# A change to a kernel

A Trainium2 kernel in Tile for eight cores. Each change is traced through the code before it is run; then its result is given, and at the end why.

## The inputs

From the reference program:

~~~python
kernel_name = 'mk_macaron_d1_jaxref_r8_0da64a'
_drawn_inputs = setup_float32
def setup_float32(seed: int=0):
    np.random.seed(seed)
    _w = jnp.asarray
    def _L0_attn_setup():
        import jax, jax.numpy as jnp
        import numpy as np
        BATCH, SEQ, D_EMBED, N_HEADS, D_HEAD = (1, 256, 128, 16, 64)
        MASK_VAL = 10000000000.0
        key = jax.random.key(0)
        ks = jax.random.split(key, 5)
        s = 1.0 / np.sqrt(D_EMBED).astype(np.float32)
        return {'x': jax.random.normal(ks[0], (BATCH, SEQ, D_EMBED), jnp.float32), 'W_Q': jax.random.normal(ks[1], (N_HEADS, D_HEAD, D_EMBED), jnp.float32) * s, 'W_K': jax.random.normal(ks[2], (N_HEADS, D_HEAD, D_EMBED), jnp.float32) * s, 'W_V': jax.random.normal(ks[3], (N_HEADS, D_HEAD, D_EMBED), jnp.float32) * s, 'W_O': jax.random.normal(ks[4], (N_HEADS, D_EMBED, D_HEAD), jnp.float32) * s}
    _L0_attn_in = _L0_attn_setup()
    def _L0_ffn_setup():
        import jax, jax.numpy as jnp
        import numpy as np
        NEG_INF = jnp.float32(-1000000000.0)
        def _router(x, Wr, br, top_k=2):
            logits = jnp.einsum('bsd,de->bse', x, Wr) + br
            _, top_idx = jax.lax.top_k(logits, top_k)
            num_experts = logits.shape[-1]
            mask = jnp.any(top_idx[..., None] == jnp.arange(num_experts), axis=-2)
            sparse_logits = jnp.where(mask, logits, NEG_INF)
            weights = jax.nn.softmax(sparse_logits, axis=-1)
            return (weights, top_idx, mask)
        key = jax.random.key(0)
        ks = jax.random.split(key, 8)
        B, S, D, E, H = (4, 256, 128, 8, 512)
        sd = 1.0 / np.sqrt(D)
        sh = 1.0 / np.sqrt(H)
        x = jax.random.normal(ks[0], (B, S, D), dtype=jnp.float32)
        Wr = jax.random.normal(ks[1], (D, E), dtype=jnp.float32) * sd
        br = jnp.zeros((E,), dtype=jnp.float32)
        W1 = jax.random.normal(ks[2], (E, D, H), dtype=jnp.float32) * sd
        b1 = jnp.zeros((E, H), dtype=jnp.float32)
        W2 = jax.random.normal(ks[3], (E, H, D), dtype=jnp.float32) * sh
        b2 = jnp.zeros((E, D), dtype=jnp.float32)
        return {'x': x, 'Wr': Wr, 'br': br, 'W1': W1, 'b1': b1, 'W2': W2, 'b2': b2}
    _L0_ffn_in = _L0_ffn_setup()
    _d = {'L0_attn_x': _L0_attn_in['x'], 'L0_attn_W_Q': _L0_attn_in['W_Q'], 'L0_attn_W_K': _L0_attn_in['W_K'], 'L0_attn_W_V': _L0_attn_in['W_V'], 'L0_attn_W_O': _L0_attn_in['W_O'], 'L0_ffn_Wr': _L0_ffn_in['Wr'], 'L0_ffn_br': _L0_ffn_in['br'], 'L0_ffn_W1': _L0_ffn_in['W1'], 'L0_ffn_b1': _L0_ffn_in['b1'], 'L0_ffn_W2': _L0_ffn_in['W2'], 'L0_ffn_b2': _L0_ffn_in['b2']}
    _x0 = _d['L0_attn_x']
    _d['L0_attn_x'] = jax.random.normal(jax.random.fold_in(jax.random.key(0), 1), (8, 512, 128), dtype=_x0.dtype)
    del _x0
    return _d
def setup_float32(seed=0):
    import zlib
    import numpy as np
    out = dict(_drawn_inputs(seed))
    spreads = {'L0_ffn_br': (0.0, 0.1), 'L0_ffn_b1': (0.0, 0.1), 'L0_ffn_b2': (0.0, 0.1)}
    factors = {}
    for name, (base, spread) in spreads.items():
        noise = np.random.default_rng([zlib.crc32(name.encode()), seed]).standard_normal(out[name].shape)
        drawn = base * np.exp(spread * noise) if base else spread * noise
        out[name] = jnp.asarray(drawn.astype(out[name].dtype))
    for name, factor in factors.items():
        out[name] = (out[name] * factor).astype(out[name].dtype)
    return out
def setup_inputs():
    return {k: jnp.asarray(v).astype(jnp.bfloat16) for k, v in setup_float32(0).items()}
~~~

## The kernel

This version passes the check below.

~~~python
import concourse.bass as bass
import concourse.tile as tile
from concourse import mybir
F32 = mybir.dt.float32
BF16 = mybir.dt.bfloat16
ACTF = mybir.ActivationFunctionType
ALU = mybir.AluOpType
AX = mybir.AxisListType
NT = 4
D = 128
E = 8
HB = 4
H = 16
EPS = 1e-5
BIG = 3.0e38
MINF = -3.0e38
def input_shard_spec():
    return {"L0_attn_x": (("core_a", "core_b", "hbm"), None, None)}
class K:
    pass
def _layernorm(k, half, x, nm, split):
    nc = k.nc
    P = k.work
    st = P.tile([128, 2, 6], F32, name=f"st_{nm}{half}")
    mv = P.tile([128, 2, 2], F32, name=f"mv_{nm}{half}")
    rs = P.tile([128, 2], F32, name=f"rs_{nm}{half}")
    for j in range(2):
        nc.vector.bn_stats(out=st[:, j, :], in_=x[:, 2 * half + j, :])
    for j in range(2):
        nc.vector.bn_aggr(out=mv[:, j, :], in_=st[:, j, :])
    nc.vector.tensor_scalar(
        out=rs[:], in0=mv[:, :, 1], scalar1=EPS, scalar2=None, op0=ALU.add
    )
    nc.gpsimd.tensor_tensor(out=rs[:], in0=rs[:], in1=k.mhalf[:], op=ALU.pow)
    hi = P.tile([128, 2, D], BF16, name=f"hi_{nm}{half}")
    if not split:
        for j in range(2):
            nc.vector.tensor_scalar(
                out=hi[:, j, :], in0=x[:, 2 * half + j, :],
                scalar1=mv[:, j, 0:1], scalar2=rs[:, j : j + 1],
                op0=ALU.subtract, op1=ALU.mult,
            )
        return hi, None
    xn = P.tile([128, 2, D], F32, name=f"xn_{nm}{half}")
    lo = P.tile([128, 2, D], BF16, name=f"lo_{nm}{half}")
    for j in range(2):
        nc.vector.tensor_scalar(
            out=xn[:, j, :], in0=x[:, 2 * half + j, :],
            scalar1=mv[:, j, 0:1], scalar2=rs[:, j : j + 1],
            op0=ALU.subtract, op1=ALU.mult,
        )
    nc.gpsimd.memset(hi[:, :, D - 1 : D], 1.0)
    nc.vector.tensor_copy(out=hi[:, :, 0 : D - 1], in_=xn[:, :, 0 : D - 1])
    nc.gpsimd.tensor_tensor(
        out=lo[:, :, 0 : D - 1], in0=xn[:, :, 0 : D - 1], in1=hi[:, :, 0 : D - 1],
        op=ALU.subtract,
    )
    nc.gpsimd.tensor_copy(out=lo[:, :, D - 1 : D], in_=xn[:, :, D - 1 : D])
    return hi, lo
def _transpose_half(k, src, dst):
    nc = k.nc
    pt = k.ps_t.tile([128, 2, 128], BF16, name="pt", tag="pt")
    for j in range(2):
        nc.tensor.transpose(pt[:, j, :], src[:, j, :], k.ident[:])
    nc.vector.tensor_copy(out=dst, in_=pt[:].rearrange("p a b -> p (a b)"))
def _router(k, half, hiT, loT, nm):
    nc = k.nc
    P = k.work
    pl = k.ps_t.tile([128, 2, E], F32, name="pl", tag="pt")
    for j in range(2):
        nc.tensor.matmul(pl[:, j, :], lhsT=hiT[:, 128 * j : 128 * (j + 1)], rhs=k.wrA[:], start=True, stop=False)
        nc.tensor.matmul(pl[:, j, :], lhsT=loT[:, 128 * j : 128 * (j + 1)], rhs=k.wrB[:], start=False, stop=True)
    lg = P.tile([128, 2, 16], F32, name=f"lg_{nm}{half}")
    nc.gpsimd.memset(lg[:, :, 8:16], MINF)
    nc.vector.tensor_copy(out=lg[:, :, 0:8], in_=pl[:])
    m8 = P.tile([128, 2, 8], F32, name=f"m8_{nm}{half}")
    rep = P.tile([128, 2, 8], F32, name=f"rep_{nm}{half}")
    nc.gpsimd.memset(rep[:], MINF)
    for j in range(2):
        nc.vector.max(out=m8[:, j, :], in_=lg[:, j, :])
    nc.vector.tensor_copy(out=rep[:, :, 0:2], in_=m8[:, :, 0:2])
    lr = P.tile([128, 2, 16], F32, name=f"lr_{nm}{half}")
    for j in range(2):
        nc.vector.match_replace(out=lr[:, j, :], in_to_replace=rep[:, j, :], in_values=lg[:, j, :], imm_value=BIG)
    mk = P.tile([128, 2, 8], F32, name=f"mk_{nm}{half}")
    nc.vector.tensor_tensor(out=mk[:], in0=lr[:, :, 0:8], in1=lg[:, :, 0:8], op=ALU.not_equal)
    ex = P.tile([128, 2, 8], F32, name=f"ex_{nm}{half}")
    nc.vector.tensor_tensor(out=ex[:], in0=lg[:, :, 0:8], in1=m8[:, :, 0:1].to_broadcast([128, 2, 8]), op=ALU.subtract)
    nc.scalar.activation(out=ex[:], in_=ex[:], func=ACTF.Exp)
    nc.vector.tensor_tensor(out=ex[:], in0=ex[:], in1=mk[:], op=ALU.mult)
    sm = P.tile([128, 2], F32, name=f"sm_{nm}{half}")
    nc.vector.reduce_sum(out=sm[:], in_=ex[:], axis=AX.X)
    nc.vector.tensor_scalar(out=sm[:], in0=sm[:], scalar1=2.0, scalar2=None, op0=ALU.mult)
    nc.vector.reciprocal(out=sm[:], in_=sm[:])
    w = P.tile([128, 2, E], F32, name=f"w_{nm}{half}")
    nc.vector.tensor_tensor(out=w[:], in0=ex[:], in1=sm[:].unsqueeze(2).to_broadcast([128, 2, 8]), op=ALU.mult)
    return w
def _ffn(k, half, x, xout, nm):
    nc = k.nc
    P = k.work
    hi, lo = _layernorm(k, half, x, nm, True)
    hiT = P.tile([128, 256], BF16, name=f"hiT_{nm}{half}")
    loT = P.tile([128, 256], BF16, name=f"loT_{nm}{half}")
    _transpose_half(k, hi, hiT[:])
    _transpose_half(k, lo, loT[:])
    w = _router(k, half, hiT, loT, nm)
    wp = P.tile([128, 2, 128], BF16, name=f"wp_{nm}{half}")
    nc.gpsimd.memset(wp[:, :, E:128], 0.0)
    nc.vector.tensor_copy(out=wp[:, :, 0:E], in_=w[:])
    wT = P.tile([128, 256], BF16, name=f"wT_{nm}{half}")
    _transpose_half(k, wp, wT[:])
    pb = k.ps_t.tile([128, 2, 128], F32, name="pb", tag="pt")
    for j in range(2):
        nc.tensor.matmul(pb[:, j, :], lhsT=wT[:, 128 * j : 128 * (j + 1)], rhs=k.b2p[:], start=True, stop=True)
    acc = P.tile([128, 2, D], F32, name=f"acc_{nm}{half}")
    nc.vector.tensor_tensor(out=acc[:], in0=pb[:], in1=x[:, 2 * half : 2 * half + 2, :], op=ALU.add)
    for e in range(E):
        up = k.ps_up.tile([128, HB, 256], F32, name="up", tag="up")
        for hb in range(HB):
            nc.tensor.matmul(up[:, hb, :], lhsT=k.w1[:, e, hb * 128 : (hb + 1) * 128], rhs=hiT[:], start=True, stop=True)
        h = k.hp.tile([128, HB, 256], BF16, name="h", tag="h")
        if e % 2 == 0:
            nc.scalar.activation(out=h[:], in_=up[:], func=ACTF.Relu)
        else:
            nc.vector.tensor_scalar(out=h[:], in0=up[:], scalar1=0.0, scalar2=None, op0=ALU.max)
        y = k.ps_y.tile([128, 2, 128], F32, name="y", tag="y")
        for j in range(2):
            for hb in range(HB):
                nc.tensor.matmul(
                    y[:, j, :], lhsT=h[:, hb, 128 * j : 128 * (j + 1)], rhs=k.w2[:, e, hb, :],
                    start=(hb == 0), stop=(hb == HB - 1),
                )
        for j in range(2):
            last = e == E - 1
            nc.vector.scalar_tensor_tensor(
                out=xout[:, 2 * half + j, :] if last else acc[:, j, :],
                in0=y[:, j, :], scalar=w[:, j, e : e + 1], in1=acc[:, j, :],
                op0=ALU.mult, op1=ALU.add,
            )
def kernel(tc, ins, outs):
    nc = tc.nc
    out = outs[0]
    k = K()
    k.nc = nc
    x = ins["L0_attn_x"]
    WQ, WK, WV, WO = (ins["L0_attn_" + n] for n in ("W_Q", "W_K", "W_V", "W_O"))
    Wr, br = ins["L0_ffn_Wr"], ins["L0_ffn_br"]
    W1, b1, W2, b2 = (ins["L0_ffn_" + n] for n in ("W1", "b1", "W2", "b2"))
    with (
        tc.sbuf_pool(name="cst", bufs=1) as C,
        tc.sbuf_pool(name="work", bufs=1) as WP,
        tc.sbuf_pool(name="hp", bufs=3) as HPOOL,
        tc.sbuf_pool(name="pp", bufs=3) as PPOOL,
    ):
        k.work, k.hp = WP, HPOOL
        xb = C.tile([128, NT, D], BF16, name="xb")
        for half in range(2):
            (nc.sync if half == 0 else nc.scalar).dma_start(
                out=xb[:, 2 * half : 2 * half + 2, :],
                in_=x[0, 256 * half : 256 * (half + 1), :].rearrange("(t p) d -> p t d", p=128),
            )
        w1 = C.tile([128, E, 512], BF16, name="w1")
        w1l = C.tile([128, E, 512], BF16, name="w1l")
        w2 = C.tile([128, E, HB, 128], BF16, name="w2")
        for q in range(4):
            s = slice(2 * q, 2 * q + 2)
            nc.scalar.dma_start(out=w1[0:127, s, :], in_=W1[s, 0:127, :].rearrange("e d h -> d e h"))
            nc.sync.dma_start(out=w1[127:128, s, :], in_=b1[s, :].unsqueeze(0))
            nc.sync.dma_start(
                out=w1l[0:127, s, :], in_=W1[s, 127:128, :].rearrange("e d h -> d e h").to_broadcast([127, 2, 512])
            )
            nc.sync.dma_start(out=w2[:, s, :, :], in_=W2[s, :, :].rearrange("e (b p) d -> p e b d", p=128))
        k.w1, k.w2 = w1, w2
        wrA = C.tile([128, E], BF16, name="wrA")
        wrB = C.tile([128, E], BF16, name="wrB")
        nc.gpsimd.dma_start(out=wrA[0:127, :], in_=Wr[0:127, :])
        nc.gpsimd.dma_start(out=wrA[127:128, :], in_=br[:].unsqueeze(0))
        nc.gpsimd.dma_start(out=wrB[:], in_=Wr[:, :])
        k.wrA, k.wrB = wrA, wrB
        b2p = C.tile([128, D], BF16, name="b2p")
        nc.gpsimd.memset(b2p[:], 0.0)
        nc.gpsimd.dma_start(out=b2p[0:E, :], in_=b2[:, :])
        k.b2p = b2p
        wq = C.tile([64, H, D], BF16, name="wq")
        wk = C.tile([64, H, D], BF16, name="wk")
        wv = C.tile([128, 8, D], BF16, name="wv")
        wo = C.tile([128, H, 64], BF16, name="wo")
        nc.sync.dma_start(out=wq[:], in_=WQ[:, :, :].rearrange("a h e -> h a e"))
        nc.sync.dma_start(out=wk[:], in_=WK[:, :, :].rearrange("a h e -> h a e"))
        nc.sync.dma_start(out=wv[:], in_=WV[:, :, :].rearrange("(a b) h e -> (b h) a e", b=2))
        nc.sync.dma_start(out=wo[:], in_=WO[:, :, :].rearrange("a e h -> e a h"))
        ident = C.tile([128, 128], BF16, name="ident")
        nc.gpsimd.memset(ident[:], 1.0)
        nc.gpsimd.affine_select(
            out=ident[:], in_=ident[:], pattern=[[-1, 128]], compare_op=ALU.is_equal,
            fill=0.0, base=0, channel_multiplier=1,
        )
        k.ident = ident
        mhalf = C.tile([128, 2], F32, name="mhalf")
        nc.gpsimd.memset(mhalf[:], -0.5)
        k.mhalf = mhalf
        vaug = C.tile([128, NT, H, 65], BF16, name="vaug")
        nc.gpsimd.memset(vaug[:, :, :, 64:65], 1.0)
        x0 = C.tile([128, NT, D], F32, name="x0")
        for half in range(2):
            nc.vector.tensor_copy(out=x0[:, 2 * half : 2 * half + 2, :], in_=xb[:, 2 * half : 2 * half + 2, :])
        for q in range(4):
            s = slice(2 * q, 2 * q + 2)
            nc.vector.tensor_tensor(out=w1[0:127, s, :], in0=w1[0:127, s, :], in1=w1l[0:127, s, :], op=ALU.subtract)
        x1 = C.tile([128, NT, D], F32, name="x1")
        x2 = C.tile([128, NT, D], F32, name="x2")
        xo = C.tile([128, NT, D], BF16, name="xo")
        with (
            tc.psum_pool(name="ps_t", bufs=1) as k.ps_t,
            tc.psum_pool(name="ps_up", bufs=2) as k.ps_up,
            tc.psum_pool(name="ps_y", bufs=2) as k.ps_y,
        ):
            for half in range(2):
                _ffn(k, half, x0, x1, "f")
        gT = C.tile([128, H, D], BF16, name="gT")
        wvT = C.tile([128, H, 64], BF16, name="wvT")
        woT = C.tile([128, 8, D], BF16, name="woT")
        kp = C.tile([128, H, 512], BF16, name="kp")
        xT = C.tile([128, 512], BF16, name="xT")
        zall = C.tile([128, NT, H], F32, name="zall")
        with (
            tc.psum_pool(name="ps_t2", bufs=1) as k.ps_t,
            tc.psum_pool(name="ps_s", bufs=2) as PS,
            tc.psum_pool(name="ps_z", bufs=3) as PZ,
        ):
            for g in range(4):
                pg = PS.tile([128, 4, D], F32, name="pg", tag="s")
                for i in range(4):
                    h = 4 * g + i
                    nc.tensor.matmul(pg[:, i, :], lhsT=wq[:, h, :], rhs=wk[:, h, :], start=True, stop=True)
                nc.vector.tensor_copy(out=gT[:, 4 * g : 4 * g + 4, :], in_=pg[:])
            pv = PZ.tile([128, 8, D], BF16, name="pv", tag="z")
            for j in range(8):
                nc.tensor.transpose(pv[:, j, :], wv[:, j, :], ident[:])
            nc.vector.tensor_copy(out=wvT[:].rearrange("p a b -> p (a b)"), in_=pv[:].rearrange("p a b -> p (a b)"))
            po = PZ.tile([128, 8, D], BF16, name="po", tag="z")
            for j in range(8):
                nc.tensor.transpose(po[:, j, :], wo[:, 2 * j : 2 * j + 2, :].rearrange("p a b -> p (a b)"), ident[:])
            nc.vector.tensor_copy(out=woT[:], in_=po[:])
            for half in range(2):
                t0 = 256 * half
                hi, _ = _layernorm(k, half, x1, "a", False)
                _transpose_half(k, hi, xT[:, t0 : t0 + 256])
                for g in range(4):
                    pk = PS.tile([128, 4, 256], F32, name="pk", tag="s")
                    for i in range(4):
                        nc.tensor.matmul(pk[:, i, :], lhsT=gT[:, 4 * g + i, :], rhs=xT[:, t0 : t0 + 256], start=True, stop=True)
                    if g % 2 == 0:
                        nc.scalar.activation(out=kp[:, 4 * g : 4 * g + 4, t0 : t0 + 256], in_=pk[:], func=ACTF.Copy)
                    else:
                        nc.vector.tensor_copy(out=kp[:, 4 * g : 4 * g + 4, t0 : t0 + 256], in_=pk[:])
                for j in range(2):
                    tb = 2 * half + j
                    pvv = PS.tile([128, 2, 512], F32, name="pvv", tag="s")
                    for i in range(2):
                        nc.tensor.matmul(
                            pvv[:, i, :], lhsT=xT[:, tb * 128 : (tb + 1) * 128],
                            rhs=wvT[:, 8 * i : 8 * i + 8, :].rearrange("p a b -> p (a b)"), start=True, stop=True,
                        )
                    nc.vector.tensor_copy(
                        out=vaug[:, tb, :, 0:64], in_=pvv[:].rearrange("p a (b c) -> p (a b) c", c=64)
                    )
                zn = WP.tile([128, 2, H, 64], BF16, name=f"zn{half}")
                W = 384 if half == 0 else 896
                for pr in range(8):
                    p = PPOOL.tile([128, 2, W], BF16, name="p", tag=f"p{half}")
                    for i in range(2):
                        h = 2 * pr + i
                        if half == 0:
                            if i == 0:
                                s = PS.tile([128, 2, 512], F32, name="s", tag="s")
                            sl = s[:, i, :]
                            nc.tensor.matmul(sl[:, 0:256], lhsT=kp[:, h, 0:128], rhs=xT[:, 0:256], start=True, stop=True)
                            nc.tensor.matmul(sl[:, 256:384], lhsT=kp[:, h, 128:256], rhs=xT[:, 128:256], start=True, stop=True)
                            if i == 1:
                                nc.scalar.activation(out=p[:], in_=s[:, :, 0:384], func=ACTF.Exp, scale=0.125)
                        else:
                            s = PS.tile([128, 1024], F32, name="s", tag="s")
                            for kb in range(3):
                                nc.tensor.matmul(
                                    s[:, 256 * kb : 256 * kb + 256], lhsT=kp[:, h, 128 * kb : 128 * kb + 128],
                                    rhs=xT[:, 256:512], start=True, stop=True,
                                )
                            nc.tensor.matmul(s[:, 768:896], lhsT=kp[:, h, 384:512], rhs=xT[:, 384:512], start=True, stop=True)
                            nc.scalar.activation(out=p[:, i, :], in_=s[:, 0:896], func=ACTF.Exp, scale=0.125)
                    nb = W // 128
                    diag = p[:].rearrange("p h (b c) -> p h b c", c=128)[:, :, nb - 3 : nb : 2, :]
                    nc.gpsimd.affine_select(
                        out=diag, in_=diag, pattern=[[0, 2], [0, 2], [1, 128]], compare_op=ALU.is_ge,
                        fill=0.0, base=0, channel_multiplier=-1,
                    )
                    z = PZ.tile([128, 2, 2, 65], F32, name="z", tag="z")
                    for j in range(2):
                        qb = 2 * half + j
                        for i in range(2):
                            h = 2 * pr + i
                            for kb in range(qb + 1):
                                if kb < 2 * half + 1:
                                    c0 = 256 * kb + 128 * j
                                else:
                                    c0 = 256 * kb
                                nc.tensor.matmul(
                                    z[:, j, i, :], lhsT=p[:, i, c0 : c0 + 128], rhs=vaug[:, kb, h, :],
                                    start=(kb == 0), stop=(kb == qb),
                                )
                    rz = zall[:, 2 * half : 2 * half + 2, 2 * pr : 2 * pr + 2]
                    nc.vector.reciprocal(out=rz, in_=z[:, :, :, 64])
                    nc.vector.tensor_tensor(
                        out=zn[:, :, 2 * pr : 2 * pr + 2, :], in0=z[:, :, :, 0:64],
                        in1=rz.unsqueeze(3).to_broadcast([128, 2, 2, 64]), op=ALU.mult,
                    )
                for j in range(2):
                    tb = 2 * half + j
                    pz = PZ.tile([128, 8, D], BF16, name="pz", tag="z")
                    for i in range(8):
                        nc.tensor.transpose(pz[:, i, :], zn[:, j, 2 * i : 2 * i + 2, :].rearrange("p a b -> p (a b)"), ident[:])
                    zT = WP.tile([128, 8, D], BF16, name=f"zT{tb}")
                    nc.vector.tensor_copy(out=zT[:], in_=pz[:])
                    pa = PZ.tile([128, D], F32, name="pa", tag="z")
                    for i in range(8):
                        nc.tensor.matmul(pa[:], lhsT=zT[:, i, :], rhs=woT[:, i, :], start=(i == 0), stop=(i == 7))
                    nc.vector.tensor_tensor(out=x2[:, tb, :], in0=pa[:], in1=x1[:, tb, :], op=ALU.add)
        with (
            tc.psum_pool(name="ps_t3", bufs=1) as k.ps_t,
            tc.psum_pool(name="ps_up3", bufs=2) as k.ps_up,
            tc.psum_pool(name="ps_y3", bufs=2) as k.ps_y,
        ):
            for half in range(2):
                _ffn(k, half, x2, xo, "g")
        every = C.tile([128, 8, NT * D], BF16, name="every")
        with tc.collective(replica_groups=[list(range(8))], shared_outs=[every[:]], sems=1) as cc:
            (recv,) = cc.sems
            inc = cc.remote_dma_broadcast_einops(
                every[:], xo[:].rearrange("p a b -> p (a b)"), remote_sem=recv, repeat="R p f -> S p R f"
            )
            cc.wait_inc(recv, inc, acquire=[every[:]])
        nc.sync.dma_start(
            out=out[:, :, :].rearrange("r (t p) d -> p r t d", p=128),
            in_=every[:].rearrange("p r (t d) -> p r t d", t=NT),
        )
~~~

## The check

Each version is built for the chip and then run in the instruction-level simulator with its race detector on. The run must end, and the outputs must be finite and agree with the reference within bounds. A version can fail by a data race, a semaphore race, a deadlock, NaN or inf, wrong values, a read of memory that it has not written, or a refusal by the build. The simulator fills memory that was never written with NaN and refuses most reads of bytes that still belong to an earlier tile. Tile gives a tile its slot at its first write; tiles of one tag take their slots in the order in which the code first writes them, while other ready work may be reordered; a deadlock over slots is found when the kernel is built.

## Change 1, to the kernel above

~~~diff
--- before.py
+++ after.py
@@ -18,58 +18,61 @@
     return {"L0_attn_x": (("core_a", "core_b", "hbm"), None, None)}
 class K:
     pass
+def _big(k, shape, name):
+    return k.ps_big.tile(shape, F32, name=name, tag="big")
+def _sm(k, shape, dtype, name):
+    return k.ps_sm.tile(shape, dtype, name=name, tag="sm")
 def _layernorm(k, half, x, nm, split):
     nc = k.nc
     P = k.work
     st = P.tile([128, 2, 6], F32, name=f"st_{nm}{half}")
     mv = P.tile([128, 2, 2], F32, name=f"mv_{nm}{half}")
     rs = P.tile([128, 2], F32, name=f"rs_{nm}{half}")
+    hi = P.tile([128, 2, D], BF16, name=f"hi_{nm}{half}")
     for j in range(2):
         nc.vector.bn_stats(out=st[:, j, :], in_=x[:, 2 * half + j, :])
     for j in range(2):
         nc.vector.bn_aggr(out=mv[:, j, :], in_=st[:, j, :])
-    nc.vector.tensor_scalar(
-        out=rs[:], in0=mv[:, :, 1], scalar1=EPS, scalar2=None, op0=ALU.add
-    )
+    nc.vector.tensor_scalar(out=rs[:], in0=mv[:, :, 1], scalar1=EPS, scalar2=None, op0=ALU.add)
     nc.gpsimd.tensor_tensor(out=rs[:], in0=rs[:], in1=k.mhalf[:], op=ALU.pow)
-    hi = P.tile([128, 2, D], BF16, name=f"hi_{nm}{half}")
+    c0 = 1 if split else 0
+    if split:
+        nc.gpsimd.memset(hi[:, :, 0:1], 1.0)
+    for j in range(2):
+        nc.vector.tensor_scalar(
+            out=hi[:, j, c0:], in0=x[:, 2 * half + j, c0:],
+            scalar1=mv[:, j, 0:1], scalar2=rs[:, j : j + 1],
+            op0=ALU.subtract, op1=ALU.mult,
+        )
     if not split:
-        for j in range(2):
-            nc.vector.tensor_scalar(
-                out=hi[:, j, :], in0=x[:, 2 * half + j, :],
-                scalar1=mv[:, j, 0:1], scalar2=rs[:, j : j + 1],
-                op0=ALU.subtract, op1=ALU.mult,
-            )
         return hi, None
     xn = P.tile([128, 2, D], F32, name=f"xn_{nm}{half}")
     lo = P.tile([128, 2, D], BF16, name=f"lo_{nm}{half}")
-    for j in range(2):
-        nc.vector.tensor_scalar(
-            out=xn[:, j, :], in0=x[:, 2 * half + j, :],
-            scalar1=mv[:, j, 0:1], scalar2=rs[:, j : j + 1],
-            op0=ALU.subtract, op1=ALU.mult,
-        )
-    nc.gpsimd.memset(hi[:, :, D - 1 : D], 1.0)
-    nc.vector.tensor_copy(out=hi[:, :, 0 : D - 1], in_=xn[:, :, 0 : D - 1])
-    nc.gpsimd.tensor_tensor(
-        out=lo[:, :, 0 : D - 1], in0=xn[:, :, 0 : D - 1], in1=hi[:, :, 0 : D - 1],
-        op=ALU.subtract,
+    nb = P.tile([128, 2], F32, name=f"nb_{nm}{half}")
+    nc.vector.scalar_tensor_tensor(
+        out=nb[:], in0=mv[:, :, 0], scalar=-1.0, in1=rs[:], op0=ALU.mult, op1=ALU.mult
     )
-    nc.gpsimd.tensor_copy(out=lo[:, :, D - 1 : D], in_=xn[:, :, D - 1 : D])
+    for j in range(2):
+        nc.scalar.activation(
+            out=xn[:, j, :], in_=x[:, 2 * half + j, :], func=ACTF.Identity,
+            scale=rs[:, j : j + 1], bias=nb[:, j : j + 1],
+        )
+    nc.gpsimd.tensor_tensor(out=lo[:, :, 1:], in0=xn[:, :, 1:], in1=hi[:, :, 1:], op=ALU.subtract)
+    nc.gpsimd.tensor_copy(out=lo[:, :, 0:1], in_=xn[:, :, 0:1])
     return hi, lo
 def _transpose_half(k, src, dst):
     nc = k.nc
-    pt = k.ps_t.tile([128, 2, 128], BF16, name="pt", tag="pt")
+    pt = _sm(k, [128, 2, 128], BF16, "pt")
     for j in range(2):
         nc.tensor.transpose(pt[:, j, :], src[:, j, :], k.ident[:])
-    nc.vector.tensor_copy(out=dst, in_=pt[:].rearrange("p a b -> p (a b)"))
+    nc.vector.tensor_copy(out=dst, in_=pt[:])
 def _router(k, half, hiT, loT, nm):
     nc = k.nc
     P = k.work
-    pl = k.ps_t.tile([128, 2, E], F32, name="pl", tag="pt")
-    for j in range(2):
-        nc.tensor.matmul(pl[:, j, :], lhsT=hiT[:, 128 * j : 128 * (j + 1)], rhs=k.wrA[:], start=True, stop=False)
-        nc.tensor.matmul(pl[:, j, :], lhsT=loT[:, 128 * j : 128 * (j + 1)], rhs=k.wrB[:], start=False, stop=True)
+    pl = _sm(k, [128, 2, E], F32, "pl")
+    for j in range(2):
+        nc.tensor.matmul(pl[:, j, :], lhsT=hiT[:, j, :], rhs=k.wrA[:], start=True, stop=False)
+        nc.tensor.matmul(pl[:, j, :], lhsT=loT[:, j, :], rhs=k.wrB[:], start=False, stop=True)
     lg = P.tile([128, 2, 16], F32, name=f"lg_{nm}{half}")
     nc.gpsimd.memset(lg[:, :, 8:16], MINF)
     nc.vector.tensor_copy(out=lg[:, :, 0:8], in_=pl[:])
@@ -87,43 +90,34 @@
     ex = P.tile([128, 2, 8], F32, name=f"ex_{nm}{half}")
     nc.vector.tensor_tensor(out=ex[:], in0=lg[:, :, 0:8], in1=m8[:, :, 0:1].to_broadcast([128, 2, 8]), op=ALU.subtract)
     nc.scalar.activation(out=ex[:], in_=ex[:], func=ACTF.Exp)
+    sm = P.tile([128, 2], F32, name=f"sm_{nm}{half}")
     nc.vector.tensor_tensor(out=ex[:], in0=ex[:], in1=mk[:], op=ALU.mult)
-    sm = P.tile([128, 2], F32, name=f"sm_{nm}{half}")
     nc.vector.reduce_sum(out=sm[:], in_=ex[:], axis=AX.X)
-    nc.vector.tensor_scalar(out=sm[:], in0=sm[:], scalar1=2.0, scalar2=None, op0=ALU.mult)
     nc.vector.reciprocal(out=sm[:], in_=sm[:])
     w = P.tile([128, 2, E], F32, name=f"w_{nm}{half}")
-    nc.vector.tensor_tensor(out=w[:], in0=ex[:], in1=sm[:].unsqueeze(2).to_broadcast([128, 2, 8]), op=ALU.mult)
+    nc.vector.scalar_tensor_tensor(
+        out=w[:], in0=ex[:], scalar=0.5, in1=sm[:].unsqueeze(2).to_broadcast([128, 2, 8]), op0=ALU.mult, op1=ALU.mult
+    )
     return w
 def _ffn(k, half, x, xout, nm):
     nc = k.nc
     P = k.work
     hi, lo = _layernorm(k, half, x, nm, True)
-    hiT = P.tile([128, 256], BF16, name=f"hiT_{nm}{half}")
-    loT = P.tile([128, 256], BF16, name=f"loT_{nm}{half}")
+    hiT = P.tile([128, 2, 128], BF16, name=f"hiT_{nm}{half}")
+    loT = P.tile([128, 2, 128], BF16, name=f"loT_{nm}{half}")
     _transpose_half(k, hi, hiT[:])
     _transpose_half(k, lo, loT[:])
     w = _router(k, half, hiT, loT, nm)
-    wp = P.tile([128, 2, 128], BF16, name=f"wp_{nm}{half}")
-    nc.gpsimd.memset(wp[:, :, E:128], 0.0)
-    nc.vector.tensor_copy(out=wp[:, :, 0:E], in_=w[:])
-    wT = P.tile([128, 256], BF16, name=f"wT_{nm}{half}")
-    _transpose_half(k, wp, wT[:])
-    pb = k.ps_t.tile([128, 2, 128], F32, name="pb", tag="pt")
-    for j in range(2):
-        nc.tensor.matmul(pb[:, j, :], lhsT=wT[:, 128 * j : 128 * (j + 1)], rhs=k.b2p[:], start=True, stop=True)
     acc = P.tile([128, 2, D], F32, name=f"acc_{nm}{half}")
-    nc.vector.tensor_tensor(out=acc[:], in0=pb[:], in1=x[:, 2 * half : 2 * half + 2, :], op=ALU.add)
     for e in range(E):
-        up = k.ps_up.tile([128, HB, 256], F32, name="up", tag="up")
+        up = _big(k, [128, HB, 256], "up")
         for hb in range(HB):
-            nc.tensor.matmul(up[:, hb, :], lhsT=k.w1[:, e, hb * 128 : (hb + 1) * 128], rhs=hiT[:], start=True, stop=True)
+            nc.tensor.matmul(
+                up[:, hb, :], lhsT=k.w1[:, e, hb, :], rhs=hiT[:].rearrange("p a b -> p (a b)"), start=True, stop=True
+            )
         h = k.hp.tile([128, HB, 256], BF16, name="h", tag="h")
-        if e % 2 == 0:
-            nc.scalar.activation(out=h[:], in_=up[:], func=ACTF.Relu)
-        else:
-            nc.vector.tensor_scalar(out=h[:], in0=up[:], scalar1=0.0, scalar2=None, op0=ALU.max)
-        y = k.ps_y.tile([128, 2, 128], F32, name="y", tag="y")
+        nc.scalar.activation(out=h[:], in_=up[:], func=ACTF.Relu)
+        y = _sm(k, [128, 2, 128], F32, "y")
         for j in range(2):
             for hb in range(HB):
                 nc.tensor.matmul(
@@ -131,12 +125,110 @@
                     start=(hb == 0), stop=(hb == HB - 1),
                 )
         for j in range(2):
-            last = e == E - 1
             nc.vector.scalar_tensor_tensor(
-                out=xout[:, 2 * half + j, :] if last else acc[:, j, :],
-                in0=y[:, j, :], scalar=w[:, j, e : e + 1], in1=acc[:, j, :],
+                out=xout[:, 2 * half + j, :] if e == E - 1 else acc[:, j, :],
+                in0=y[:, j, :], scalar=w[:, j, e : e + 1],
+                in1=x[:, 2 * half + j, :] if e == 0 else acc[:, j, :],
                 op0=ALU.mult, op1=ALU.add,
             )
+        if e == 3:
+            wp = P.tile([128, 2, 128], BF16, name=f"wp_{nm}{half}")
+            nc.gpsimd.memset(wp[:, :, E:128], 0.0)
+            nc.gpsimd.tensor_copy(out=wp[:, :, 0:E], in_=w[:])
+            wT = P.tile([128, 2, 128], BF16, name=f"wT_{nm}{half}")
+            _transpose_half(k, wp, wT[:])
+            pb = _sm(k, [128, 2, 128], F32, "pb")
+            for j in range(2):
+                nc.tensor.matmul(pb[:, j, :], lhsT=wT[:, j, :], rhs=k.b2p[:], start=True, stop=True)
+            nc.vector.tensor_tensor(out=acc[:], in0=pb[:], in1=acc[:], op=ALU.add)
+def _attn(k, half, x1, x2):
+    nc = k.nc
+    P = k.work
+    xT, kp, gT, vaug, wvT, woT = k.xT, k.kp, k.gT, k.vaug, k.wvT, k.woT
+    t0 = 256 * half
+    hi, _ = _layernorm(k, half, x1, "a", False)
+    _transpose_half(k, hi, xT[:, t0 : t0 + 256].rearrange("d (p j) -> d j p", j=2))
+    for g in range(4):
+        pk = _big(k, [128, 4, 256], "pk")
+        for i in range(4):
+            nc.tensor.matmul(pk[:, i, :], lhsT=gT[:, 4 * g + i, :], rhs=xT[:, t0 : t0 + 256], start=True, stop=True)
+        if g % 2 == 0:
+            nc.scalar.activation(out=kp[:, 4 * g : 4 * g + 4, t0 : t0 + 256], in_=pk[:], func=ACTF.Copy)
+        else:
+            nc.vector.tensor_copy(out=kp[:, 4 * g : 4 * g + 4, t0 : t0 + 256], in_=pk[:])
+        if g % 2 == 0:
+            tb = 2 * half + g // 2
+            for i in range(2):
+                pvv = _sm(k, [128, 8, 64], F32, "pvv")
+                nc.tensor.matmul(
+                    pvv[:].rearrange("p a b -> p (a b)"), lhsT=xT[:, tb * 128 : (tb + 1) * 128],
+                    rhs=wvT[:, 8 * i : 8 * i + 8, :].rearrange("p a b -> p (a b)"), start=True, stop=True,
+                )
+                nc.vector.tensor_copy(out=vaug[:, tb, 8 * i : 8 * i + 8, 0:64], in_=pvv[:])
+    zn = P.tile([128, 2, H, 64], BF16, name=f"zn{half}")
+    zT = P.tile([128, 8, 256], BF16, name=f"zT{half}")
+    W = 384 if half == 0 else 896
+    nb = W // 128
+    for pr in range(8):
+        p = k.pp.tile([128, 2, W], BF16, name="p", tag=f"p{half}")
+        s = None
+        for i in range(2):
+            h = 2 * pr + i
+            if half == 0:
+                if i == 0:
+                    s = _big(k, [128, 2, 512], "s")
+                nc.tensor.matmul(s[:, i, 0:256], lhsT=kp[:, h, 0:128], rhs=xT[:, 0:256], start=True, stop=True)
+                nc.tensor.matmul(s[:, i, 256:384], lhsT=kp[:, h, 128:256], rhs=xT[:, 128:256], start=True, stop=True)
+                if i == 1:
+                    nc.scalar.activation(out=p[:], in_=s[:, :, 0:384], func=ACTF.Exp, scale=0.125)
+            else:
+                s = _big(k, [128, 1024], "s")
+                for kb in range(3):
+                    nc.tensor.matmul(
+                        s[:, 256 * kb : 256 * kb + 256], lhsT=kp[:, h, 128 * kb : 128 * kb + 128],
+                        rhs=xT[:, 256:512], start=True, stop=True,
+                    )
+                nc.tensor.matmul(s[:, 768:896], lhsT=kp[:, h, 384:512], rhs=xT[:, 384:512], start=True, stop=True)
+                nc.scalar.activation(out=p[:, i, :], in_=s[:, 0:896], func=ACTF.Exp, scale=0.125)
+        diag = p[:].rearrange("p h (b c) -> p h b c", c=128)[:, :, nb - 3 : nb : 2, :]
+        nc.gpsimd.affine_select(
+            out=diag, in_=diag, pattern=[[0, 2], [0, 2], [1, 128]], compare_op=ALU.is_ge,
+            fill=0.0, base=0, channel_multiplier=-1,
+        )
+        z = _sm(k, [128, 2, 2, 65], F32, "z")
+        for j in range(2):
+            qb = 2 * half + j
+            for i in range(2):
+                h = 2 * pr + i
+                for kb in range(qb + 1):
+                    c0 = 256 * kb + 128 * j if kb < 2 * half + 1 else 256 * kb
+                    nc.tensor.matmul(
+                        z[:, j, i, :], lhsT=p[:, i, c0 : c0 + 128], rhs=vaug[:, kb, h, :],
+                        start=(kb == 0), stop=(kb == qb),
+                    )
+        rz = k.zall[:, 2 * half : 2 * half + 2, 2 * pr : 2 * pr + 2]
+        nc.vector.reciprocal(out=rz, in_=z[:, :, :, 64])
+        nc.vector.tensor_tensor(
+            out=zn[:, :, 2 * pr : 2 * pr + 2, :], in0=z[:, :, :, 0:64],
+            in1=rz.unsqueeze(3).to_broadcast([128, 2, 2, 64]), op=ALU.mult,
+        )
+        if pr % 2 == 1:
+            pz = _sm(k, [128, 2, 256], BF16, "pz")
+            for u in range(2):
+                for j in range(2):
+                    hh = 2 * (pr - 1 + u)
+                    nc.tensor.transpose(
+                        pz[:, u, 128 * j : 128 * (j + 1)], zn[:, j, hh : hh + 2, :].rearrange("p a b -> p (a b)"), k.ident[:]
+                    )
+            nc.vector.tensor_copy(out=zT[:, pr - 1 : pr + 1, :], in_=pz[:])
+    pa = _sm(k, [128, 2, D], F32, "pa")
+    zTj = zT[:].rearrange("p i (q j) -> p i j q", j=2)
+    for j in range(2):
+        for i in range(8):
+            nc.tensor.matmul(pa[:, j, :], lhsT=zTj[:, i, j, :], rhs=woT[:, i, :], start=(i == 0), stop=(i == 7))
+    nc.vector.tensor_tensor(
+        out=x2[:, 2 * half : 2 * half + 2, :], in0=pa[:], in1=x1[:, 2 * half : 2 * half + 2, :], op=ALU.add
+    )
 def kernel(tc, ins, outs):
     nc = tc.nc
     out = outs[0]
@@ -148,39 +240,38 @@
     W1, b1, W2, b2 = (ins["L0_ffn_" + n] for n in ("W1", "b1", "W2", "b2"))
     with (
         tc.sbuf_pool(name="cst", bufs=1) as C,
-        tc.sbuf_pool(name="work", bufs=1) as WP,
-        tc.sbuf_pool(name="hp", bufs=3) as HPOOL,
-        tc.sbuf_pool(name="pp", bufs=3) as PPOOL,
+        tc.sbuf_pool(name="work", bufs=1) as k.work,
+        tc.sbuf_pool(name="hp", bufs=3) as k.hp,
+        tc.sbuf_pool(name="pp", bufs=3) as k.pp,
+        tc.psum_pool(name="ps_big", bufs=2) as k.ps_big,
+        tc.psum_pool(name="ps_sm", bufs=4) as k.ps_sm,
     ):
-        k.work, k.hp = WP, HPOOL
         xb = C.tile([128, NT, D], BF16, name="xb")
         for half in range(2):
             (nc.sync if half == 0 else nc.scalar).dma_start(
                 out=xb[:, 2 * half : 2 * half + 2, :],
-                in_=x[0, 256 * half : 256 * (half + 1), :].rearrange("(t p) d -> p t d", p=128),
-            )
-        w1 = C.tile([128, E, 512], BF16, name="w1")
-        w1l = C.tile([128, E, 512], BF16, name="w1l")
+                in_=x[0, 256 * half : 256 * (half + 1), :].rearrange("(p j) d -> p j d", j=2),
+            )
+        w1r = C.tile([128, E, 512], BF16, name="w1r")
+        w1 = C.tile([128, E, HB, 128], BF16, name="w1")
         w2 = C.tile([128, E, HB, 128], BF16, name="w2")
-        for q in range(4):
-            s = slice(2 * q, 2 * q + 2)
-            nc.scalar.dma_start(out=w1[0:127, s, :], in_=W1[s, 0:127, :].rearrange("e d h -> d e h"))
-            nc.sync.dma_start(out=w1[127:128, s, :], in_=b1[s, :].unsqueeze(0))
+        b1p = C.tile([128, 512], BF16, name="b1p")
+        nc.vector.memset(b1p[:], 0.0)
+        nc.scalar.dma_start(out=b1p[0:E, :], in_=b1[:, :])
+        nc.sync.dma_start(out=w1r[:, 0:1, :], in_=W1[0:1, :, :].rearrange("e d h -> d e h"))
+        wrB = C.tile([128, E], BF16, name="wrB")
+        nc.sync.dma_start(out=wrB[:], in_=Wr[:, :])
+        brt = C.tile([1, E], BF16, name="brt")
+        nc.sync.dma_start(out=brt[:], in_=br[:].unsqueeze(0))
+        for a, b in ((1, 3), (3, 5), (5, 8)):
+            nc.sync.dma_start(out=w1r[:, a:b, :], in_=W1[a:b, :, :].rearrange("e d h -> d e h"))
+            a2, b2_ = {1: (0, 2), 3: (2, 5), 5: (5, 8)}[a]
             nc.sync.dma_start(
-                out=w1l[0:127, s, :], in_=W1[s, 127:128, :].rearrange("e d h -> d e h").to_broadcast([127, 2, 512])
-            )
-            nc.sync.dma_start(out=w2[:, s, :, :], in_=W2[s, :, :].rearrange("e (b p) d -> p e b d", p=128))
+                out=w2[:, a2:b2_, :, :].rearrange("p e b d -> p e (b d)"),
+                in_=W2[a2:b2_, :, :].rearrange("e (p b) d -> p e (b d)", b=HB),
+            )
         k.w1, k.w2 = w1, w2
-        wrA = C.tile([128, E], BF16, name="wrA")
-        wrB = C.tile([128, E], BF16, name="wrB")
-        nc.gpsimd.dma_start(out=wrA[0:127, :], in_=Wr[0:127, :])
-        nc.gpsimd.dma_start(out=wrA[127:128, :], in_=br[:].unsqueeze(0))
-        nc.gpsimd.dma_start(out=wrB[:], in_=Wr[:, :])
-        k.wrA, k.wrB = wrA, wrB
         b2p = C.tile([128, D], BF16, name="b2p")
-        nc.gpsimd.memset(b2p[:], 0.0)
-        nc.gpsimd.dma_start(out=b2p[0:E, :], in_=b2[:, :])
-        k.b2p = b2p
         wq = C.tile([64, H, D], BF16, name="wq")
         wk = C.tile([64, H, D], BF16, name="wk")
         wv = C.tile([128, 8, D], BF16, name="wv")
@@ -189,6 +280,8 @@
         nc.sync.dma_start(out=wk[:], in_=WK[:, :, :].rearrange("a h e -> h a e"))
         nc.sync.dma_start(out=wv[:], in_=WV[:, :, :].rearrange("(a b) h e -> (b h) a e", b=2))
         nc.sync.dma_start(out=wo[:], in_=WO[:, :, :].rearrange("a e h -> e a h"))
+        k.mhalf = C.tile([128, 2], F32, name="mhalf")
+        nc.gpsimd.memset(k.mhalf[:], -0.5)
         ident = C.tile([128, 128], BF16, name="ident")
         nc.gpsimd.memset(ident[:], 1.0)
         nc.gpsimd.affine_select(
@@ -196,150 +289,71 @@
             fill=0.0, base=0, channel_multiplier=1,
         )
         k.ident = ident
-        mhalf = C.tile([128, 2], F32, name="mhalf")
-        nc.gpsimd.memset(mhalf[:], -0.5)
-        k.mhalf = mhalf
+        shear = C.tile([128, 128], BF16, name="shear")
+        nc.gpsimd.tensor_copy(out=shear[:], in_=ident[:])
+        nc.gpsimd.memset(shear[0:1, :], -1.0)
+        nc.gpsimd.memset(shear[:, 0:1], 0.0)
+        sel = C.tile([128, E, 128], BF16, name="sel")
+        nc.gpsimd.memset(sel[:], 0.0)
+        nc.gpsimd.tensor_copy(out=sel[:, :, 0:1], in_=ident[:, 0:E].unsqueeze(2))
+        wrA = C.tile([128, E], BF16, name="wrA")
+        nc.gpsimd.tensor_copy(out=wrA[:], in_=wrB[:])
+        nc.gpsimd.tensor_copy(out=wrA[0:1, :], in_=brt[:])
+        k.wrA, k.wrB = wrA, wrB
+        nc.gpsimd.memset(b2p[:], 0.0)
+        nc.gpsimd.dma_start(out=b2p[0:E, :], in_=b2[:, :])
+        k.b2p = b2p
         vaug = C.tile([128, NT, H, 65], BF16, name="vaug")
         nc.gpsimd.memset(vaug[:, :, :, 64:65], 1.0)
-        x0 = C.tile([128, NT, D], F32, name="x0")
-        for half in range(2):
-            nc.vector.tensor_copy(out=x0[:, 2 * half : 2 * half + 2, :], in_=xb[:, 2 * half : 2 * half + 2, :])
-        for q in range(4):
-            s = slice(2 * q, 2 * q + 2)
-            nc.vector.tensor_tensor(out=w1[0:127, s, :], in0=w1[0:127, s, :], in1=w1l[0:127, s, :], op=ALU.subtract)
+        k.vaug = vaug
         x1 = C.tile([128, NT, D], F32, name="x1")
         x2 = C.tile([128, NT, D], F32, name="x2")
         xo = C.tile([128, NT, D], BF16, name="xo")
-        with (
-            tc.psum_pool(name="ps_t", bufs=1) as k.ps_t,
-            tc.psum_pool(name="ps_up", bufs=2) as k.ps_up,
-            tc.psum_pool(name="ps_y", bufs=2) as k.ps_y,
-        ):
-            for half in range(2):
-                _ffn(k, half, x0, x1, "f")
+        for e0, n in ((0, 1), (1, 2), (3, 2), (5, 2), (7, 1)):
+            pw = _big(k, [128, 2, 512], "pw")
+            for i in range(n):
+                nc.tensor.matmul(pw[:, i, :], lhsT=shear[:], rhs=w1r[:, e0 + i, :], start=True, stop=False)
+                nc.tensor.matmul(pw[:, i, :], lhsT=sel[:, e0 + i, :], rhs=b1p[:], start=False, stop=True)
+            nc.scalar.activation(
+                out=w1[:, e0 : e0 + n, :, :],
+                in_=pw[:, 0:n, :].rearrange("d e (p b) -> d e b p", b=HB), func=ACTF.Copy,
+            )
+        for half in range(2):
+            _ffn(k, half, xb, x1, "f")
         gT = C.tile([128, H, D], BF16, name="gT")
         wvT = C.tile([128, H, 64], BF16, name="wvT")
         woT = C.tile([128, 8, D], BF16, name="woT")
-        kp = C.tile([128, H, 512], BF16, name="kp")
-        xT = C.tile([128, 512], BF16, name="xT")
-        zall = C.tile([128, NT, H], F32, name="zall")
-        with (
-            tc.psum_pool(name="ps_t2", bufs=1) as k.ps_t,
-            tc.psum_pool(name="ps_s", bufs=2) as PS,
-            tc.psum_pool(name="ps_z", bufs=3) as PZ,
-        ):
-            for g in range(4):
-                pg = PS.tile([128, 4, D], F32, name="pg", tag="s")
-                for i in range(4):
-                    h = 4 * g + i
-                    nc.tensor.matmul(pg[:, i, :], lhsT=wq[:, h, :], rhs=wk[:, h, :], start=True, stop=True)
-                nc.vector.tensor_copy(out=gT[:, 4 * g : 4 * g + 4, :], in_=pg[:])
-            pv = PZ.tile([128, 8, D], BF16, name="pv", tag="z")
-            for j in range(8):
-                nc.tensor.transpose(pv[:, j, :], wv[:, j, :], ident[:])
-            nc.vector.tensor_copy(out=wvT[:].rearrange("p a b -> p (a b)"), in_=pv[:].rearrange("p a b -> p (a b)"))
-            po = PZ.tile([128, 8, D], BF16, name="po", tag="z")
-            for j in range(8):
-                nc.tensor.transpose(po[:, j, :], wo[:, 2 * j : 2 * j + 2, :].rearrange("p a b -> p (a b)"), ident[:])
-            nc.vector.tensor_copy(out=woT[:], in_=po[:])
-            for half in range(2):
-                t0 = 256 * half
-                hi, _ = _layernorm(k, half, x1, "a", False)
-                _transpose_half(k, hi, xT[:, t0 : t0 + 256])
-                for g in range(4):
-                    pk = PS.tile([128, 4, 256], F32, name="pk", tag="s")
-                    for i in range(4):
-                        nc.tensor.matmul(pk[:, i, :], lhsT=gT[:, 4 * g + i, :], rhs=xT[:, t0 : t0 + 256], start=True, stop=True)
-                    if g % 2 == 0:
-                        nc.scalar.activation(out=kp[:, 4 * g : 4 * g + 4, t0 : t0 + 256], in_=pk[:], func=ACTF.Copy)
-                    else:
-                        nc.vector.tensor_copy(out=kp[:, 4 * g : 4 * g + 4, t0 : t0 + 256], in_=pk[:])
-                for j in range(2):
-                    tb = 2 * half + j
-                    pvv = PS.tile([128, 2, 512], F32, name="pvv", tag="s")
-                    for i in range(2):
-                        nc.tensor.matmul(
-                            pvv[:, i, :], lhsT=xT[:, tb * 128 : (tb + 1) * 128],
-                            rhs=wvT[:, 8 * i : 8 * i + 8, :].rearrange("p a b -> p (a b)"), start=True, stop=True,
-                        )
-                    nc.vector.tensor_copy(
-                        out=vaug[:, tb, :, 0:64], in_=pvv[:].rearrange("p a (b c) -> p (a b) c", c=64)
-                    )
-                zn = WP.tile([128, 2, H, 64], BF16, name=f"zn{half}")
-                W = 384 if half == 0 else 896
-                for pr in range(8):
-                    p = PPOOL.tile([128, 2, W], BF16, name="p", tag=f"p{half}")
-                    for i in range(2):
-                        h = 2 * pr + i
-                        if half == 0:
-                            if i == 0:
-                                s = PS.tile([128, 2, 512], F32, name="s", tag="s")
-                            sl = s[:, i, :]
-                            nc.tensor.matmul(sl[:, 0:256], lhsT=kp[:, h, 0:128], rhs=xT[:, 0:256], start=True, stop=True)
-                            nc.tensor.matmul(sl[:, 256:384], lhsT=kp[:, h, 128:256], rhs=xT[:, 128:256], start=True, stop=True)
-                            if i == 1:
-                                nc.scalar.activation(out=p[:], in_=s[:, :, 0:384], func=ACTF.Exp, scale=0.125)
-                        else:
-                            s = PS.tile([128, 1024], F32, name="s", tag="s")
-                            for kb in range(3):
-                                nc.tensor.matmul(
-                                    s[:, 256 * kb : 256 * kb + 256], lhsT=kp[:, h, 128 * kb : 128 * kb + 128],
-                                    rhs=xT[:, 256:512], start=True, stop=True,
-                                )
-                            nc.tensor.matmul(s[:, 768:896], lhsT=kp[:, h, 384:512], rhs=xT[:, 384:512], start=True, stop=True)
-                            nc.scalar.activation(out=p[:, i, :], in_=s[:, 0:896], func=ACTF.Exp, scale=0.125)
-                    nb = W // 128
-                    diag = p[:].rearrange("p h (b c) -> p h b c", c=128)[:, :, nb - 3 : nb : 2, :]
-                    nc.gpsimd.affine_select(
-                        out=diag, in_=diag, pattern=[[0, 2], [0, 2], [1, 128]], compare_op=ALU.is_ge,
-                        fill=0.0, base=0, channel_multiplier=-1,
-                    )
-                    z = PZ.tile([128, 2, 2, 65], F32, name="z", tag="z")
-                    for j in range(2):
-                        qb = 2 * half + j
-                        for i in range(2):
-                            h = 2 * pr + i
-                            for kb in range(qb + 1):
-                                if kb < 2 * half + 1:
-                                    c0 = 256 * kb + 128 * j
-                                else:
-                                    c0 = 256 * kb
-                                nc.tensor.matmul(
-                                    z[:, j, i, :], lhsT=p[:, i, c0 : c0 + 128], rhs=vaug[:, kb, h, :],
-                                    start=(kb == 0), stop=(kb == qb),
-                                )
-                    rz = zall[:, 2 * half : 2 * half + 2, 2 * pr : 2 * pr + 2]
-                    nc.vector.reciprocal(out=rz, in_=z[:, :, :, 64])
-                    nc.vector.tensor_tensor(
-                        out=zn[:, :, 2 * pr : 2 * pr + 2, :], in0=z[:, :, :, 0:64],
-                        in1=rz.unsqueeze(3).to_broadcast([128, 2, 2, 64]), op=ALU.mult,
-                    )
-                for j in range(2):
-                    tb = 2 * half + j
-                    pz = PZ.tile([128, 8, D], BF16, name="pz", tag="z")
-                    for i in range(8):
-                        nc.tensor.transpose(pz[:, i, :], zn[:, j, 2 * i : 2 * i + 2, :].rearrange("p a b -> p (a b)"), ident[:])
-                    zT = WP.tile([128, 8, D], BF16, name=f"zT{tb}")
-                    nc.vector.tensor_copy(out=zT[:], in_=pz[:])
-                    pa = PZ.tile([128, D], F32, name="pa", tag="z")
-                    for i in range(8):
-                        nc.tensor.matmul(pa[:], lhsT=zT[:, i, :], rhs=woT[:, i, :], start=(i == 0), stop=(i == 7))
-                    nc.vector.tensor_tensor(out=x2[:, tb, :], in0=pa[:], in1=x1[:, tb, :], op=ALU.add)
-        with (
-            tc.psum_pool(name="ps_t3", bufs=1) as k.ps_t,
-            tc.psum_pool(name="ps_up3", bufs=2) as k.ps_up,
-            tc.psum_pool(name="ps_y3", bufs=2) as k.ps_y,
-        ):
-            for half in range(2):
-                _ffn(k, half, x2, xo, "g")
-        every = C.tile([128, 8, NT * D], BF16, name="every")
-        with tc.collective(replica_groups=[list(range(8))], shared_outs=[every[:]], sems=1) as cc:
-            (recv,) = cc.sems
-            inc = cc.remote_dma_broadcast_einops(
-                every[:], xo[:].rearrange("p a b -> p (a b)"), remote_sem=recv, repeat="R p f -> S p R f"
-            )
-            cc.wait_inc(recv, inc, acquire=[every[:]])
-        nc.sync.dma_start(
-            out=out[:, :, :].rearrange("r (t p) d -> p r t d", p=128),
-            in_=every[:].rearrange("p r (t d) -> p r t d", t=NT),
-        )
+        k.gT, k.wvT, k.woT = gT, wvT, woT
+        k.kp = C.tile([128, H, 512], BF16, name="kp")
+        k.xT = C.tile([128, 512], BF16, name="xT")
+        k.zall = C.tile([128, NT, H], F32, name="zall")
+        for g in range(4):
+            pg = _sm(k, [128, 4, D], F32, "pg")
+            for i in range(4):
+                h = 4 * g + i
+                nc.tensor.matmul(pg[:, i, :], lhsT=wq[:, h, :], rhs=wk[:, h, :], start=True, stop=True)
+            nc.vector.tensor_copy(out=gT[:, 4 * g : 4 * g + 4, :], in_=pg[:])
+        pv = _sm(k, [128, 8, D], BF16, "pv")
+        for j in range(8):
+            nc.tensor.transpose(pv[:, j, :], wv[:, j, :], ident[:])
+        nc.vector.tensor_copy(out=wvT[:].rearrange("p a b -> p (a b)"), in_=pv[:].rearrange("p a b -> p (a b)"))
+        po = _sm(k, [128, 8, D], BF16, "po")
+        for j in range(8):
+            nc.tensor.transpose(po[:, j, :], wo[:, 2 * j : 2 * j + 2, :].rearrange("p a b -> p (a b)"), ident[:])
+        nc.vector.tensor_copy(out=woT[:], in_=po[:])
+        for half in range(2):
+            _attn(k, half, x1, x2)
+        every = C.tile([128, 2, 8, 256], BF16, name="every")
+        for half in range(2):
+            _ffn(k, half, x2, xo, "g")
+            with tc.collective(replica_groups=[list(range(8))], shared_outs=[every[:, half]], sems=1) as cc:
+                (recv,) = cc.sems
+                inc = cc.remote_dma_broadcast_einops(
+                    every[:, half], xo[:, 2 * half : 2 * half + 2, :].rearrange("p a b -> p (a b)"),
+                    remote_sem=recv, repeat="R p f -> S p R f",
+                )
+                cc.wait_inc(recv, inc, acquire=[every[:, half]])
+            nc.sync.dma_start(
+                out=out[:, 256 * half : 256 * half + 256, :].rearrange("r (p j) d -> p r (j d)", j=2),
+                in_=every[:, half],
+            )
~~~

### Trace

1. The diff, in order.
- Helpers `_big` and `_sm`: tags "big" and "sm" in two PSUM pools that live for the whole kernel.
- `_layernorm`: the constant column moves from 127 to 0, `hi` comes straight from `x`, `xn` comes from ScalarE, and `nb` is new.
- `_transpose_half`, `_router`: the tiles `hiT`, `loT` and `wT` that they write or read become [128, 2, 128], and the 0.5 is folded into `w`.
- `_ffn`: `acc` starts from `x`, the b2 term moves to e == 3, and Relu is always on ScalarE.
- `_attn`: new function, with tokens interleaved as 2p+j.
- Loads: `w1r`, `b1p`, `brt`; `shear` and `sel` build `w1` through PSUM tag "big".
- The end: two collectives on `every[:, half]`, and one output DMA per half.

2. PSUM space. "big": `up` [4, 256] F32 is 4096 bytes, as are `pw`, `pk` and `s`; two banks times two buffers is four banks. "sm": `pvv` is 8·64·4 = 2048 bytes, `pg` 2048, `pv`/`po` 8·128·2 = 2048, `z` 1040, `y` and `pa` 1024; one bank times four is four. The sum is exactly eight, and no other PSUM pool remains.

3. Does any matmul output cross a bank? `pw[:, i, :]` is 512 F32, one bank each. `s[:, 768:896]` lies in the second bank, and `s[:, 256:512]` ends at 2048 bytes. `up[:, hb, :]` takes 1 KiB, two to a bank. None crosses.

4. Accumulation groups sharing a bank. The Trainium skill's PSUM page says a first matmul clears the written-bits of the whole bank over its quadrants, so an open group must not be interrupted. In `pl`, j=0 runs start then stop before j=1 begins. In `pa`, j=0 runs i=0..7 before j=1. In `z`, each (j, i) finishes its kb loop first. In `pw`, each i has its own bank. Every group is closed before its neighbour starts.

5. Is `w1` the right matrix? `shear` is the identity with row 0 set to -1 and then column 0 set to 0. Output row d≥1 is W1[d] − W1[0]; row 0 is 0. `sel[k, e, 0]` is 1 where k = e, so the second matmul adds b1[e] to row 0 only. Normalised values sum to zero over d, so xn_0 = −Σ of the others and the product is preserved; `hi` column 0 is 1.0 and brings the bias. The rows of `b1p` from 8 up are zeroed by `nc.vector.memset(b1p[:], 0.0)`, which Tile orders before the overlapping DMA.

6. Expert coverage. W1 loads cover 0, 1–2, 3–4, 5–7. W2 loads cover 0–1, 2–4, 5–7. The `pw` trips cover 0, 1–2, 3–4, 5–6, 7. With n=1, only `pw[:, 0:1, :]` is read, so its unwritten second bank stays untouched.

7. Hidden-unit order. `"d e (p b) -> d e b p"` puts hidden unit 4p+b at w1[.., b, p], so `up[p, hb]` holds unit 4p+hb. `w2` comes from `"e (p b) d -> p e (b d)"`, row 4p+b at w2[p, e, b]. The contraction pairs the same units.

8. Layernorm split. `nb` = −mean·rs, and `xn` = rs·x + nb by Identity. `hi[:, j, 1:]` is written by VectorE and column 0 by the memset; `lo[:, :, 1:]` and `lo[:, :, 0:1]` together fill `lo`. With split False, c0 = 0 and all of `hi` is written. The skill allows scale and bias as per-partition pointers and a bf16 input. Rounding of `xn` changes in the last fp32 bits only, and `lo` is measured from that `xn`.

9. Router operands. `wrA` copies `wrB`, then row 0 is overwritten from `brt`; both are GpSimd instructions on tracked tiles, starting at partition 0. `loT` row 0 carries xn_0 and `wrB` row 0 is Wr[0], so expert logits are br + Σ Wr·xn. The removed factor 2 on `sm` returns as `scalar=0.5`.

10. `acc` through the trips. e=0 reads `x` and writes `acc`; e=1, 2, 3 read and write `acc`; after e=3, `pb` + `acc`; e=7 writes `xout`. There is no read before the first write. For "f", `x` is the bf16 `xb`, from which the removed `x0` was an exact copy.

11. Token order, the likeliest place for wrong values. `xb` holds token 256·half + 2p + j. `hiT` flattened gives column 128j+p; `h[:, hb, 128*j : ...]` returns partition p, block j, matching `w[:, j, e]`. In attention, `xT[...].rearrange("d (p j) -> d j p", j=2)` writes block j, position p to column 2p+j, so `xT`, `kp` and `vaug` are in natural order and the causal mask holds. `zT` columns are natural, and `zTj[:, i, j, :]` picks 2q+j for partition q, which is x1's layout. The order is consistent.

12. Attention heads. For pr=1, `hh` = 0 then 2, filling zT[:, 0:2]; for pr=7, 12 then 14, filling zT[:, 6:8]. `woT[:, i, :]` uses heads 2i, 2i+1, the same pair. `pvv` is made at g=0 (tb=2·half) and g=2 (tb=2·half+1), both values of i, before any `z`. All of `vaug` that half 0 reads is written by then.

13. Can the shared tags lock? "big" holds `up`, whose reader is a Relu needing only an `h` slot; `h` is freed by the `y` matmuls. At e=3, `y`, `pt`, `pb` come in order, and `pb` needs `wT`, whose `pt` is first written earlier. In `_attn`, `z` needs `p`, which needs `s` in "big"; `pz` needs `zn` from earlier `z` tiles. Each tile's reader depends only on tiles first written before it in its tag. No cycle appears.

14. Operand legality. GpSimd touches only SBUF, `wp`, `lo`, `sel`, `shear`, `wrA` and `p` among them. Transposes are bf16 into bf16 with even counts. VectorE reads one PSUM tensor in `y`·w+acc and in `pb`+acc. ScalarE reads `pw` with step 4, which is legal from PSUM. Nothing to refuse is found.

15. The two collectives. Does the second broadcast disturb the first output DMA? `every[:, 0]` and `every[:, 1]` are disjoint 4 KiB runs in a partition. Each broadcast reads only its own half of `xo`, and half 1 is written elsewhere. Each block asks for its own `sems=1` and waits its own `inc` with `acquire=[every[:, half]]` before the DMA of that half. How the builder assigns those semaphores and readies a peer is not printed. The output view `"r (p j) d -> p r (j d)"` matches columns j·128+d.

16. Forecast. Every value path closes, PSUM fits exactly, and no cycle over slots is seen. The riskiest new access is the second collective's remote write into the tile `every`; it is closed by `shared_outs=[every[:, half]]` and `cc.wait_inc(recv, inc, acquire=[every[:, half]])` on a disjoint half. A pass is expected, with residual doubt on semaphores between the collectives.

Verdict before the run: it passes the check (chance of passing: 80 in 100).

### Result

The version passed the check.

## Why change 1 passed

A near version was refused by the build:

~~~text
AssertionError: Memset output 0 (b1p_118) accesses 96 partitions starting at partition 32; an SBUF/PSUM operand of a non-DMA instruction must start at partition 0 (up to 128 partitions), 64 (up to 64) or 32 or 96 (up to 32)
~~~

From that version to this one:

~~~diff
--- before.py
+++ after.py
@@ -34,7 +34,6 @@
     for j in range(2):
         nc.vector.bn_aggr(out=mv[:, j, :], in_=st[:, j, :])
-    nc.gpsimd.tensor_scalar(
-        out=rs[:], in0=mv[:, :, 1], scalar1=EPS, scalar2=-0.5, op0=ALU.add, op1=ALU.pow
-    )
+    nc.vector.tensor_scalar(out=rs[:], in0=mv[:, :, 1], scalar1=EPS, scalar2=None, op0=ALU.add)
+    nc.gpsimd.tensor_tensor(out=rs[:], in0=rs[:], in1=k.mhalf[:], op=ALU.pow)
     c0 = 1 if split else 0
     if split:
@@ -258,5 +257,6 @@
         w2 = C.tile([128, E, HB, 128], BF16, name="w2")
         b1p = C.tile([128, 512], BF16, name="b1p")
-        nc.sync.dma_start(out=b1p[0:E, :], in_=b1[:, :])
+        nc.vector.memset(b1p[:], 0.0)
+        nc.scalar.dma_start(out=b1p[0:E, :], in_=b1[:, :])
         nc.sync.dma_start(out=w1r[:, 0:1, :], in_=W1[0:1, :, :].rearrange("e d h -> d e h"))
         wrB = C.tile([128, E], BF16, name="wrB")
@@ -281,4 +281,6 @@
         nc.sync.dma_start(out=wv[:], in_=WV[:, :, :].rearrange("(a b) h e -> (b h) a e", b=2))
         nc.sync.dma_start(out=wo[:], in_=WO[:, :, :].rearrange("a e h -> e a h"))
+        k.mhalf = C.tile([128, 2], F32, name="mhalf")
+        nc.gpsimd.memset(k.mhalf[:], -0.5)
         ident = C.tile([128, 128], BF16, name="ident")
         nc.gpsimd.memset(ident[:], 1.0)
@@ -292,5 +294,4 @@
         nc.gpsimd.memset(shear[0:1, :], -1.0)
         nc.gpsimd.memset(shear[:, 0:1], 0.0)
-        nc.gpsimd.memset(b1p[32:128, :], 0.0)
         sel = C.tile([128, E, 128], BF16, name="sel")
         nc.gpsimd.memset(sel[:], 0.0)
~~~

The easiest place to break is `b1p`. The matmul `lhsT=sel[:, e0 + i, :], rhs=b1p[:]` contracts all 128 partitions, yet b1 fills only `b1p[0:E, :]`, 8 rows. The other 120 must be written first. Zeros in `sel` do not excuse them, since zero times NaN is NaN.

`nc.vector.memset(b1p[:], 0.0)` writes all 128 partitions from partition 0, and the later DMA into rows 0 to 7 is ordered behind it by Tile.

The near version instead had `nc.gpsimd.memset(b1p[32:128, :], 0.0)`: 96 partitions from partition 32. The rule that decides it comes from the message: a non-DMA operand starting at 32 may cover at most 32 partitions. The build stopped there. Behind it stood a second fault, not run: rows 8 to 31, 24 rows, had no writer, so the matmul would have read unwritten bytes. The whole-tile memset removes both.

Elsewhere, PSUM fills exactly eight banks: two 4096-byte "big" slots and four "sm" slots of one bank each. The token order 2p+j is undone by `"d (p j) -> d j p"` and restored by `zTj`. The output DMA of each half reads `every[:, half]`, named in `acquire`, so it waits for the count.

On a chip. No chip run of this version is shown, and a pass in the simulator leaves that open.

The trace in hindsight. Step 5 decided it for `b1p`: it names the memset and the rows it must fill. Neither it nor step 14 tests that operand's start partition, the rule the near version broke.

Step 13 is false in "depends only on tiles first written before it in its tag": `z` in "sm" needs `p`, read from `s` in "big", and Relu on `up` in "big" needs an `h` slot freed by matmuls into `y` in "sm". These cross-tag dependencies all point backward in code order, so no cycle follows.

Step 15 is false in "waits its own `inc`": `wait_inc` by default executes nothing; the later output DMA waits. That step left semaphore assignment and peer readiness to unprinted lines; the pass settles that doubt for the checker.

To carry over. When a short load feeds a full 128-partition matmul, check that every remaining row is written first, and that a compute instruction clearing those rows starts at an allowed partition with an allowed count: from 32, at most 32.
